# A change to a kernel

A Trainium2 kernel in Tile. Each change is traced through the code before it is run; then its result is given, and at the end why.

## The inputs

From the reference program:

~~~python
kernel_name = 'mk_cond_seq_d1_seqx_r2_45b632'
~~~

The reference program's inputs, by name, type and shape:

~~~text
x: float32 [2, 2048, 512]
cond_1024: float32 [2, 512]
L0_cond_Wqkv: float32 [512, 1536]
L0_cond_Wproj: float32 [512, 512]
L0_cond_bproj: float32 [512]
L0_cond_W1: float32 [512, 2048]
L0_cond_b1: float32 [2048]
L0_cond_W2: float32 [2048, 512]
L0_cond_b2: float32 [512]
L0_cond_g1: float32 [512]
L0_cond_be1: float32 [512]
L0_cond_g2: float32 [512]
L0_cond_be2: float32 [512]
L0_cond_Wada: float32 [512, 3072]
L0_cond_bada: float32 [3072]
~~~

## The kernel

This version passes the check below. Parts that the changes do not touch are left out, as marked.

~~~python
from contextlib import ExitStack
import concourse.bass as bass
import concourse.tile as tile
from concourse import mybir
from concourse._compat import with_exitstack
from concourse.masks import make_causal_mask, make_identity
F32 = mybir.dt.float32
F32R = mybir.dt.float32r
BF16 = mybir.dt.bfloat16
AF = mybir.ActivationFunctionType
ALU = mybir.AluOpType
AX = mybir.AxisListType
PSUM = bass.MemoryType.PSUM
DRAM = bass.MemoryType.DRAM
P = 128
H = 16
HD = 32
EPS = 1e-5
QB = 512
MT = 512
MASKED = -1e30
@with_exitstack
def dit_block_kernel(
    ctx: ExitStack,
    tc: tile.TileContext,
    x: bass.AP,
    cond: bass.AP,
    Wqkv: bass.AP,
    Wproj: bass.AP,
    bproj: bass.AP,
    W1: bass.AP,
    b1: bass.AP,
    W2: bass.AP,
    b2: bass.AP,
    g1: bass.AP,
    be1: bass.AP,
    g2: bass.AP,
    be2: bass.AP,
    Wada: bass.AP,
    bada: bass.AP,
    out: bass.AP,
):
    nc = tc.nc
    B, T, D = x.shape
    HID = W1.shape[1]
    C = D // P
    FC = HID // P
    NT = T // P
    HC = P // HD
    TQ = QB // P
    NQ = T // QB
    MTT = MT // P
    NG = T // MT
    LAG = 2
    E_BUFS = 12
    EE_BUFS = 12
    AHEAD = 3
    const = ctx.enter_context(tc.tile_pool(name="const", bufs=1))
    dram = ctx.enter_context(tc.tile_pool(name="scratch", bufs=1, space=DRAM))
    def pool(name, bufs=1, **kw):
        return tc.tile_pool(name=name, bufs=bufs, reuse_waits="tile", **kw)
    bp_cm = pool("batch")
    bp = bp_cm.__enter__()
    ident = const.tile([P, P], F32, tag="ident", name="ident")
    make_identity(nc, ident)
    causal = bp.tile([P, QB], F32, tag="causal", name="causal")
    nc.gpsimd.memset(causal[:, : QB - P], 0.0)
    make_causal_mask(nc, causal[:, QB - P :], mask_val=MASKED)
    ones = bp.tile([P, P], F32, tag="ones", name="ones")
    nc.gpsimd.memset(ones, 1.0)
    eps = const.tile([P, 1], F32, tag="eps", name="eps")
    nc.gpsimd.memset(eps, EPS)
    sel = bp.tile([P, P], F32R, tag="sel", name="sel")
    nc.vector.tensor_scalar(sel, ones, -1.0, None, ALU.mult)
    tmask = bp.tile([P, TQ + 1], F32, tag="tmask", name="tmask")
    nc.vector.tensor_reduce(
        tmask[:, :TQ],
        ident.rearrange("p (h t l) -> p t h l", h=HC, l=2)[:, :TQ],
        axis=AX.XY,
        op=ALU.add,
    )
    nc.vector.tensor_copy(tmask[:, TQ:], tmask[:, TQ - 1 : TQ])
    fold, mhl = [], []
    for n in range(2):
        f = bp.tile([P, QB + P], F32R, tag=f"fold{n}", name=f"fold{n}")
        fold.append(f)
    for n in range(AHEAD + 1):
        m = bp.tile([P, HC, HD], F32R, tag=f"mhl{n}", name=f"mhl{n}")
        nc.vector.memset(m.bitcast(F32), 0.0)
        mhl.append(m)
    pickc = const.tile([P, 2, B], F32, tag="pickc", name="pickc")
    pick = const.tile([P, 2, B, P], F32, tag="pick", name="pick")
    def picks():
        two = ident.rearrange("p (k r b) -> p k r b", k=2, r=2)[:, :, :, :B]
        nc.vector.tensor_tensor(pickc, two[:, 0], two[:, 1], ALU.add)
        nc.vector.tensor_copy(pick, pickc.unsqueeze(3).to_broadcast([P, 2, B, P]))
    first_sqrt = const.tile([P, 1], F32, tag="first", name="first")
    nc.scalar.activation(first_sqrt, eps, AF.Sqrt)
    cols = const.tile([P, 64], F32, tag="cols", name="cols")
    mod = const.tile([P, 6, C, B], F32, tag="mod", name="mod")
    modr = const.tile([P, D], F32, tag="modr", name="modr")
    nc.gpsimd.memset(modr, 0.0)
    a1 = const.tile([P, C, B], F32, tag="a1", name="a1")
    c1 = const.tile([P, C, B], F32, tag="c1", name="c1")
    a2 = const.tile([P, C, B], F32, tag="a2", name="a2")
    c2 = const.tile([P, C, B], F32, tag="c2", name="c2")
    mv1 = const.tile([P, B * NT, 2], F32, tag="mv1", name="mv1")
    rstd1 = const.tile([P, B * NT], F32, tag="rstd1", name="rstd1")
    mv2 = const.tile([P, B * NT, 2], F32, tag="mv2", name="mv2")
    rstd2 = const.tile([P, B * NT], F32, tag="rstd2", name="rstd2")
    bgate = bp.tile([P, D], F32, tag="bgate", name="bgate")
    n_cond = B * C
    r_g1 = n_cond
    r_be1, r_g2, r_be2 = r_g1 + C, r_g1 + 2 * C, r_g1 + 3 * C
    r_b1 = r_g1 + 4 * C
    r_b2 = r_b1 + FC
    n_rows = r_b2 + C
    qd = [
        [dram.tile([2, P, T], F32, tag=f"q{b}{c}", name=f"q{b}{c}") for c in range(C)]
        for b in range(B)
    ]
    kd = [
        [dram.tile([2, P, T], F32, tag=f"k{b}{c}", name=f"k{b}{c}") for c in range(C)]
        for b in range(B)
    ]
    n_early = (C - 1) * NQ
    sums_d, inv_d = [
        [dram.tile([C * NQ, HC, QB], F32, tag=f"{t}{b}", name=f"{t}{b}") for b in range(B)]
        for t in ("sum", "inv")
    ]
    wide_d = [
        [dram.tile([P, C, QB], F32, tag=f"wide{b}{i}", name=f"wide{b}{i}") for i in range(NQ)]
        for b in range(B)
    ]
    od = [
        [dram.tile([P, C, QB], F32, tag=f"o{b}{i}", name=f"o{b}{i}") for i in range(NQ)]
        for b in range(B)
    ]
    x1d = [
        dram.tile([P, D], F32, tag=f"x1d{n}", name=f"x1d{n}") for n in range(B * NT)
    ]
    w1d = [
        dram.tile([P, 7, C // 2, P], F32, tag=f"w1d{f}", name=f"w1d{f}")
        for f in range(FC // 2)
    ]
    w2d = dram.tile([P, FC // 2, 7, D // 2], F32, tag="w2d", name="w2d")
    def col(r, n):
        return cols[:, r : r + n]
    def x_rows(n):
        t0 = (n % NT) * P
        return x[n // NT, t0 : t0 + P, :]
    def mm(*args, **kw):
        return tc.keep_in_program_order(nc.tensor.matmul(*args, **kw))
    def act(ins):
        return tc.keep_in_program_order(ins)
    def transpose(dst, src):
        n = src.shape[0]
        return tc.keep_in_program_order(nc.tensor.transpose(dst, src, ident[:n, :n]))
    def stats(pool_, xt, n, mv, keep=False):
        st = pool_.tile([P, 6], F32, tag="stat", name="stat", bufs=2)
        ins = nc.vector.bn_stats(st, xt)
        if keep:
            act(ins)
        nc.vector.bn_aggr(mv[:, n, :], st)
    def inv_std(mv, rstd, lo, hi):
        nc.scalar.activation(rstd[:, lo:hi], mv[:, lo:hi, 1], AF.Sqrt, bias=eps)
        nc.vector.reciprocal(rstd[:, lo:hi], rstd[:, lo:hi])
    def rows_of(psum, r, b, tag):
        ps = psum.tile([P, D], F32, tag=tag, name="ps_rows")
        mm(ps, pick[:, r, b, :], modr, start=True, stop=True)
        return ps
    def transposed(pool_, psum, xts, n0, mv, rstd, a, c, b, dst):
        count = len(xts)
        per = 512 // (count * P)
        xns = []
        for t, xt in enumerate(xts):
            xn = pool_.tile([P, D], F32, tag="xn", name="xn", bufs=3)
# ... lines 178 to 180 left out
            )
            xns.append(xn)
        banks = []
        for cc in range(0, C, per):
            ps = psum.tile([P, per, count * P], F32, tag="mm", name="ps_xt")
            for ci in range(per):
                for t in range(count):
# ... lines 188 to 190 left out
                    )
            banks.append(ps)
        def modulate():
            for k in range(C):
                src = banks[k // per][:, k % per, :]
                if k % 2 == 0:
# ... lines 197 to 199 left out
                    )
                else:
                    nc.scalar.activation(
                        dst[:, k, :], src, AF.Identity,
                        bias=c[:, k, b : b + 1], scale=a[:, k, b : b + 1],
                    )
        return modulate
    units = []
    for c in range(C):
        order = range(NQ) if c == 0 else (0, 2, 1, 3)
        units += [(c, i) for i in order]
    last_order = [i for _, i in units[-NQ:]]
    def cost(w, masked):
        return w + 250 if masked else w + 190
    ps_s_cm = pool("ps_s", bufs=2, space=PSUM)
    ps_sp = ps_s_cm.__enter__()
    class Row:
        def __init__(self, b):
            self.b = b
            self.vv = bp.tile([P, NT, D], F32, tag="vv", name="vv")
            self.kst, self.qst, self.pools = {}, {}, {0: bp}
            self.at = 0
            self.todo = [
                (u, h, t, kb)
                for u, (_, i) in enumerate(units)
                for h in range(HC)
                for t in range(TQ)
                for kb in range(i + 1)
            ]
            self.mx = None
            self.spent = 0
            self.rows_made = 0
        def load_keys(self, c, g, n=1):
            tok = slice(g * MT, (g + n) * MT)
            if g == 0:
                self.kst[c] = self.pools[c % 2].tile(
                    [P, HC, T], F32R, tag=f"kst{c % 2}", name="kst"
                )
            for r in range(4):
                nc.sync.dma_start(
                    self.kst[c][r * HD : (r + 1) * HD, :, tok].bitcast(F32),
                    kd[self.b][c][r % 2, :, tok].rearrange("(h d) t -> d h t", d=HD),
                )
        def load_queries(self, u):
            c, i = units[u]
            t = bp.tile([P, HC, QB], F32R, tag="qst", name="qst", bufs=AHEAD + 1)
            for r in range(4):
                nc.sync.dma_start(
                    t[r * HD : (r + 1) * HD].bitcast(F32),
                    qd[self.b][c][r // 2, :, i * QB : (i + 1) * QB].rearrange(
                        "(h d) t -> d h t", d=HD
                    ),
                )
            self.qst[u] = t
        def load_sums(self, u0, u1):
            w = (u1 - u0) * HC * QB // P
            tag = "r" if u1 - u0 > 1 else "r1"
            self.r = bp.tile([P, w], F32, tag=tag, name="r")
            nc.sync.dma_start(self.r, self.flat(sums_d, u0, u1))
        def flat(self, d, u0, u1):
            d = d[self.b][u0:u1].rearrange("u h q -> (u h q)")
            return d.rearrange("(p f) -> p f", p=P)
        def invert(self, u0, u1):
            act(nc.vector.reciprocal(self.r, self.r))
            nc.sync.dma_start(self.flat(inv_d, u0, u1), self.r)
        def widen(self, u, dst=None):
            c, i = units[u]
            dst = wide_d[self.b][i][:, c, :] if dst is None else dst
            nc.sync.dma_start(
                dst,
                inv_d[self.b][u].unsqueeze(1).to_broadcast([HC, HD, QB]),
            )
        def inverses(self, u, n):
# ... lines 273 to 275 left out
            if (k, n) == (0, 2):
                self.load_sums(0, n_early)
            elif (k, n) == (1, 2):
                self.invert(0, n_early)
                self.early = sorted(
                    range(n_early), key=lambda v: last_order.index(units[v][1])
                )
            elif k and (k > 1 or n > 2) and self.early:
                self.widen(self.early.pop(0))
            if k and n == 3:
                self.load_sums(u - 1, u)
            elif k and n == 6:
                self.invert(u - 1, u)
                self.widen(u - 1)
        def old_queries(self):
            t = bp.tile([P, HC, QB], F32R, tag="qst", name="qst", bufs=AHEAD + 1)
            return t.bitcast(F32)
        def prefetch(self):
            st = bp.tile([P, HC, T], F32R, tag="kst0", name="kst")
# ... lines 295 to 298 left out
            ]
            self.xt_s = [st[:, (2 * C + n) * QB : (2 * C + n + 1) * QB] for n in range(TQ)]
            self.wproj = st[:, 3 * C * QB :].rearrange("p (c d) -> p c d", c=C)
            t = self.old_queries()
            self.next_s = [t[:, n, :] for n in range(TQ)]
            b = self.b
            nc.sync.dma_start(self.wproj, Wproj.rearrange("(c p) f -> p c f", p=P))
            nc.sync.dma_start(bgate, bproj.partition_broadcast(P))
            nc.sync.dma_start(self.at_s[0], od[b][last_order[0]])
            for t in range(TQ):
                nc.sync.dma_start(self.xt_s[t], x_rows(b * NT + last_order[0] * TQ + t))
            for t in range(TQ):
                if b + 1 < B:
                    nc.sync.dma_start(self.next_s[t], x_rows((b + 1) * NT + t))
                else:
                    nc.sync.dma_start(self.next_s[t], x1d[t])
            nc.sync.dma_start(self.at_s[1], od[b][last_order[1]])
        def prepare(self, n):
            if n == 3:
                self.prefetch()
            elif n == 5:
                ps = rows_of(ps_sp, 0, self.b, "s")
                self.rb_s = [self.old_queries() for _ in range(2)]
# ... lines 322 to 333 left out
        def width(self, u, h, t, kb):
            last = kb == units[u][1]
            return ((t + 1) * P if last else QB), last
        def bank(self, u, h, t, kb, s):
            c, i = units[u]
            w, last = self.width(u, h, t, kb)
            mx = self.mx
            mm(
# ... lines 342 to 346 left out
            )
            m = mx[:, h * TQ + t, kb : kb + 1]
            if last:
                junk = bp.tile([P, QB], BF16, tag="junk", name="junk")
# ... lines 351 to 353 left out
                )
            else:
                nc.vector.tensor_reduce(m, s[:, :w], axis=AX.X, op=ALU.max)
            self.spent += cost(w, last)
        def split(self, u, mx, s):
            hl = mhl[u % (AHEAD + 1)][:, :, : 2 * TQ].rearrange(
                "p h (t l) -> p h t l", l=2
            )
            mx = mx.rearrange("p (h t) n -> p h t n", h=HC)
            m = s[:, : HC * TQ].rearrange("p (h t) -> p h t", h=HC)
            nc.vector.tensor_reduce(m, mx, axis=AX.X, op=ALU.max)
            nc.vector.tensor_reduce(hl[:, :, :, 0], mx, axis=AX.X, op=ALU.max)
            nc.vector.tensor_tensor(
                hl[:, :, :, 1], m, hl[:, :, :, 0].bitcast(F32), ALU.subtract
            )
        def count(self, upto, last_unit):
            n, spent = 0, self.spent
            for item in self.todo:
                if item[0] > last_unit or spent >= upto:
                    break
                spent += cost(*self.width(*item))
                n += 1
            return n
        def score(self, n, borrow=None):
            for k in range(n):
                if borrow and k % 2 == 0:
                    s = borrow()
                else:
                    s = ps_sp.tile([P, QB], F32, tag="s", name="s")
                item = self.todo.pop(0)
                u = item[0]
                if self.mx is None:
                    self.mx = bp.tile(
                        [P, HC * TQ, units[u][1] + 1], F32, tag="mx", name="mx", bufs=3
                    )
                self.bank(*item, s)
                if not self.todo or self.todo[0][0] != u:
                    self.split(u, self.mx, s)
                    self.mx = None
                    self.at += 1
        def rows(self, u):
            assert u < self.at and u == self.rows_made
            self.rows_made += 1
            ps = ps_sp.tile([P, P], F32, tag="s", name="ps_m")
# ... lines 398 to 400 left out
            nc.vector.tensor_tensor(
                fold[u % 2].rearrange("p (t q) -> p t q", t=TQ + 1),
                ps.unsqueeze(1).to_broadcast([P, TQ + 1, P]),
                tmask.unsqueeze(2).to_broadcast([P, TQ + 1, P]),
                ALU.mult,
            )
    cum, spent = [], 0
    for _, i in units:
        spent += HC * sum(
            cost(QB, False) * i + cost((t + 1) * P, True) for t in range(TQ)
        )
        cum.append(spent)
    def attention_phase(row):
        b, vv, kst, qst = row.b, row.vv, row.kst, row.qst
        with pool(f"att{b}") as ap, pool(
            f"ps_st{b}", bufs=HC, space=PSUM
        ) as ps_stp, pool(f"ps_o{b}", space=PSUM) as ps_op:
            row.pools[1] = ap
            n_bank = [0]
            def scores_t(u, step, n):
                def st_bank():
                    n_bank[0] += u == len(units) - 1
                    if n_bank[0] % 6 >= HC:
                        return ps_sp.tile([P, QB], F32, tag="s", name="st")
                    return ps_stp.tile([P, QB], F32, tag="st", name="st")
                c, i = units[u]
                tiles = steps_of[u][step]
                q0 = tiles[0][1]
                w = sum(QB - q for _, q in tiles)
                sts, es = [], []
                for h in range(HC):
                    g = slice(h * HD, (h + 1) * HD)
                    st = st_bank()
                    mm(
                        st[:, :w], sel[g, :], fold[u % 2][g, q0 : q0 + w],
                        start=True, stop=False,
                    )
                    sts.append(st)
                for h in range(HC):
                    at = 0
                    for j, q in tiles:
                        mm(
                            sts[h][:, at : at + QB - q],
                            kst[c][:, h, j * P : (j + 1) * P],
                            qst[u][:, h, q:],
                            start=False, stop=at + QB - q == w,
                        )
                        at += QB - q
                    e = ap.tile([P, QB], F32, tag="e", name="e", bufs=E_BUFS)
                    act(nc.scalar.activation(e[:, :w], sts[h][:, :w], AF.Exp))
                    if tiles[0][0] >= i * TQ:
                        d = e.rearrange("p (t k) -> p t k", k=P)[:, 0 : TQ : TQ - 1, :]
                        d = d[:, : len(tiles), :]
                        act(
                            nc.gpsimd.affine_select(
                                d, d, pattern=[[0, len(tiles)], [1, P]],
                                compare_op=ALU.is_ge, fill=0.0,
                                base=0, channel_multiplier=-1,
                            )
                        )
                    es.append(e)
                    if h < 2 and n >= 3 or h >= HC - n and n < 3:
                        row.score(1)
                if n >= 3:
                    row.score(1, st_bank)
                    row.score(min(n, HC) - 3)
                return es, max(0, n - HC)
            def new_sums():
                return [
                    ap.tile([P, QB], F32, tag="ee", name="ee", bufs=EE_BUFS)
                    for _ in range(HC)
                ]
            def add(u, h, dst, x, y):
                engine = nc.vector if u == len(units) - 1 else nc.gpsimd
                act(engine.tensor_tensor(dst, x, y, ALU.add))
            def pair_sums(u, es0, es1):
                out = new_sums()
                for h in range(HC):
                    add(u, h, out[h], es0[h], es1[h])
                return out
            def four_sums(u, ee0, ee1, heads):
                for h in heads:
                    add(u, h, ee0[h], ee0[h], ee1[h])
            def products(dst, lhs, es, q0, at, first, last):
                for h in range(HC):
                    mm(
                        dst[h * HD : (h + 1) * HD, q0:], lhs(h),
                        es[h][:, at : at + QB - q0], start=first, stop=last,
                    )
            def finish(u, o, sm):
                c, i = units[u]
                ot = ap.tile([P, QB], F32, tag="ot", name="ot", bufs=2)
                act(nc.scalar.copy(ot, o))
                sums = ap.tile([P, QB], F32, tag="sums", name="sums", bufs=2)
                act(nc.scalar.copy(sums, sm))
                nc.sync.dma_start(sums_d[b][u], sums[0:P:HD, :])
                nc.sync.dma_start(od[b][i][:, c, :], ot)
            pending = []
            now = 0
            def flush(upto):
                while pending and pending[0][0] <= upto:
                    pending.pop(0)[1]()
            steps_of = [
                [[(j, 0)] for j in range(i * TQ + 1)]
                + [[(i * TQ + 1, P), (i * TQ + 3, 3 * P)], [(i * TQ + 2, 2 * P)]]
                for _, i in units
            ]
            weight = []
            for u, (c, i) in enumerate(units):
                for n, tiles in enumerate(steps_of[u]):
                    w = sum(QB - q for _, q in tiles)
                    weight.append(1250 + (12 if n < i * TQ else 14) * w // 2)
            starts = [sum(len(s) for s in steps_of[:u]) for u in range(len(units) + 1)]
            def due(u, step):
                rate, past = 0.0, weight[step]
                for v in range(u + 1, len(units)):
                    left = sum(weight[step : max(step + 1, starts[v] - 3)])
                    rate = max(rate, (cum[v] - row.spent) / left)
                return row.spent + rate * past
            for u, (c, i) in enumerate(units):
                if NQ <= u + AHEAD < len(units):
                    row.load_queries(u + AHEAD)
                if u % NQ == 0 and c + 1 < C:
                    row.load_keys(c + 1, 0, NG)
                steps = len(steps_of[u])
                for n_step, tiles in enumerate(steps_of[u]):
                    last = n_step == steps - 1
                    if n_step == 0:
                        summed, later = set(), []
                        o = ps_op.tile([P, QB], F32, tag="o", name="o")
                        sm = ps_op.tile([P, QB], F32, tag="sm", name="sm")
                    ready = row.at
                    n = row.count(
                        due(u, starts[u] + n_step) - QB // 2, u + AHEAD - (n_step < 2)
                    )
                    es, rest = scores_t(u, n_step, n)
                    rest = len(row.todo) - rest
                    make_rows = False
                    if u + 1 < len(units) and row.rows_made == u + 1:
                        if last:
                            row.score(row.count(cum[-1], u + 1))
                        make_rows = last or (ready > u + 1 and n_step >= 1)
                    row.inverses(u, n_step)
                    if u == len(units) - 1:
                        row.prepare(n_step)
                    flush(now)
                    if make_rows:
                        row.rows(u + 1)
                    row.score(max(0, len(row.todo) - rest))
                    def tile_by_tile(dst, lhs, es, tiles, first, last):
                        at = 0
                        for n, (j, q) in enumerate(tiles):
                            products(
                                dst, lambda h: lhs(j, h), es, q, at,
                                first and n == 0, last and n == len(tiles) - 1,
                            )
                            at += QB - q
                    def values(es=es, tiles=tiles, c=c, o=o, first=n_step == 0, last=last):
                        tile_by_tile(
                            o,
                            lambda j, h: vv[:, j, (c * HC + h) * HD : (c * HC + h + 1) * HD],
                            es, tiles, first, last,
                        )
                    def row_sums(es, last, tiles=((0, 0),), sm=sm, summed=summed):
                        first = not summed
                        summed.add(len(summed))
                        tile_by_tile(sm, lambda j, h: ones[:, :HD], es, tiles, first, last)
                    if later:
                        four_sums(u, *later.pop(0))
                    pending.append((now + LAG, values))
                    if n_step >= i * TQ:
                        pending.append(
                            (
                                now + LAG,
                                lambda f=row_sums, es=es, tiles=tiles, last=last: f(
                                    es, last, tiles
                                ),
                            )
                        )
                    elif n_step % 2 == 0:
                        even = es
                    else:
                        ee = pair_sums(u, even, es)
                        if n_step % 4 == 1:
                            ee0 = ee
                        else:
                            end = n_step + 1 == i * TQ
                            for heads in ([(0, 1), (2, 3)] if end else [range(HC)]):
                                later.append((ee0, ee, heads))
                            pending.append(
                                (
                                    now + LAG + 2 + end,
                                    lambda f=row_sums, ee=ee0: f(ee, False),
                                )
                            )
                    if last:
                        pending.append((now + LAG, lambda u=u, o=o, sm=sm: finish(u, o, sm)))
                    pending.sort(key=lambda p: p[0])
                    now += 1
            flush(now + LAG)
    class Qkv:
        def __init__(self, row, qp, psum):
            self.row, self.qp, self.psum = row, qp, psum
            self.xts, self.xmT = {}, {}
            self.w = qp.tile([P, C, 3 * D], F32, tag="wqkv", name="wqkv")
        def load_x(self, g):
            xts = []
            for t in range(MTT):
                xt = self.qp.tile([P, D], F32, tag="x", name="x", bufs=4)
                nc.sync.dma_start(xt, x_rows(self.row.b * NT + g * MTT + t))
                xts.append(xt)
            self.xts[g] = xts
        def load_w(self, queue):
            w_v = Wqkv.rearrange("(c p) f -> p c f", p=P)
            for f in range(0, 3 * D, D):
                act(queue.dma_start(self.w[:, :, f : f + D], w_v[:, :, f : f + D]))
        def stats(self, g, t, keep=False):
            n0 = self.row.b * NT + g * MTT
            stats(self.qp, self.xts[g][t], n0 + t, mv1, keep)
            if t == MTT - 1:
                inv_std(mv1, rstd1, n0, n0 + MTT)
        def norm(self, g, j):
            b = self.row.b
            if j == 0:
                if g > b:
                    for t in range(MTT):
                        self.stats(g, t)
                self.xmT[g] = self.qp.tile([P, C, MT], F32, tag="xmT", name="xmT", bufs=2)
            return transposed(
                self.qp, self.psum, self.xts[g][2 * j : 2 * j + 2],
                b * NT + g * MTT + 2 * j, mv1, rstd1, a1, c1, b,
                self.xmT[g][:, :, j * 2 * P : (j + 1) * 2 * P],
            )
        def group(self, g, hp, between, among):
            row, w, psum = self.row, self.w, self.psum
            b, xmT = row.b, self.xmT[g]
            tok = slice(g * MT, (g + 1) * MT)
            n = 0
            for f in range(C):
                for which in range(2):
                    ps = psum.tile([P, MT], F32, tag="mm", name="ps_qk")
                    w0 = which * D + f * P
                    for k in range(C):
                        mm(
                            ps, w[:, k, w0 : w0 + P], xmT[:, k, :],
                            start=(k == 0), stop=(k == C - 1),
                        )
                        among(n, k)
                    hl = hp.tile([P, 2, MT], F32R, tag="hl", name="hl", bufs=2)
                    scale = HD**-0.5 if which == 0 else 1.0
                    nc.scalar.activation(hl[:, 0, :], ps, AF.Copy, scale=scale)
                    nc.vector.scalar_tensor_tensor(
                        hl[:, 1, :], ps, scale, hl[:, 0, :].bitcast(F32),
                        ALU.mult, ALU.subtract,
                    )
                    dst = (qd if which == 0 else kd)[b][f]
                    nc.sync.dma_start(
                        dst[:, :, tok].rearrange("l p t -> p l t"), hl.bitcast(F32)
                    )
                    between(n)
                    n += 1
                if f == 0:
                    row.load_keys(0, g)
                    row.load_queries(g)
            for t in range(MTT):
                ps = psum.tile([P, D], F32, tag="mm", name="ps_v")
                for k in range(C):
# ... lines 668 to 675 left out
        def run(self, hp, also):
            row = self.row
            for g in range(NG):
                def between(n):
                    if g + 1 < NG:
                        if n == 0 and g + 1 not in self.xts:
                            self.load_x(g + 1)
                        if n in (5, 8):
                            self.norm(g + 1, n // 8)()
                    also(g, n)
                def among(n, k):
                    if g > 0 and n >= 2:
                        past = 4 * (n - 2) + k + 1
                        if g == 1:
                            row.score(row.count(cum[0] * past / 40, 0))
                        else:
                            past += 40 * (g - 2)
                            row.score(
                                row.count(
                                    cum[0] + (cum[2] - cum[0]) * past / 80,
                                    1 if g == 2 and n < 7 else 2,
                                )
                            )
# ... lines 699 to 703 left out
    class Quarters:
        def __init__(self):
            self.rooms, self.more_rooms, self.at = [], None, 0
            self.to = []
        def quarters(self, f):
# ... lines 709 to 722 left out
        def store(self):
            while self.to:
                dst, w = self.to.pop()
                nc.gpsimd.dma_start(dst, w)
        def step(self):
            self.store()
            f, self.at = self.at, self.at + 1
            if f >= FC:
                return
            if not self.rooms:
                self.rooms = self.more_rooms()
            w = self.rooms.pop(0).rearrange("p (n c d) -> p n c d", n=7, d=P)
            for n, src in zip((2, 1, 6, 5), self.quarters(f)):
                nc.gpsimd.dma_start(w[:, n], src)
# ... lines 737 to 744 left out
            if f < FC // 2:
                self.to.append((w1d[f], w))
            else:
                self.to.append(
                    (w2d[:, f - FC // 2], w.rearrange("p n c d -> p n (c d)"))
                )
    def project_phase(row, psum, between):
        b = row.b
        with pool(f"proj{b}") as pp:
            n = 0
            ats = list(row.at_s)
            rbs = {1: row.rb_s[1], 2: row.old_queries(), 3: row.rb_s[0]}
            rows_x = [b * NT + i * TQ + t for i in last_order for t in range(TQ)]
            xts = list(row.xt_s)
            def tokens(upto):
                while len(xts) < min(upto, NT):
                    xt = pp.tile([P, D], F32, tag="xt", name="xt", bufs=6)
                    nc.sync.dma_start(xt, x_rows(rows_x[len(xts)]))
                    xts.append(xt)
            row.load_sums(len(units) - 1, len(units))
            tokens(TQ + 6)
            for k, i in enumerate(last_order):
                if k in (0, 1):
                    at = pp.tile([P, C, QB], F32, tag="at", name="at", bufs=2)
                    nc.sync.dma_start(at, od[b][last_order[k + 2]])
                    ats.append(at)
                at = ats[k]
                for t in range(TQ):
                    if n == 0:
# ... lines 774 to 776 left out
                        )
                    elif n == 3:
                        row.invert(len(units) - 1, len(units))
                    elif n == 4:
                        row.widen(len(units) - 1, rbs[3][:, C - 1, :])
                    tokens(n + 6)
                    nt, xt = rows_x[n], xts[n]
                    act(nc.gpsimd.tensor_tensor(xt, xt, bgate, ALU.add))
                    ps = psum.tile([P, D], F32, tag="mm", name="ps_o")
# ... lines 786 to 804 left out
    ) as ps_mm:
        rows = wp.tile([n_rows, P], F32, tag="rows", name="rows")
# ... lines 807 to 818 left out
        def load_wada(s0, s1):
            w = wp.tile([P, 2, C, D], F32, tag="wada", name="wada")
            if s0 % 3 == 2:
                mr = modr
            else:
                mr = wp.tile([P, D], F32, tag="mr", name="mr")
# ... lines 825 to 838 left out
        ps_c = ps_mm.tile([P, n_rows], F32, tag="mm", name="ps_c")
        transpose(ps_c, rows)
        nc.vector.tensor_copy(cols[:, :n_rows], ps_c)
        sc = wp.tile([P, C, HD], F32, tag="sc", name="sc")
        nc.vector.memset(sc, 0.0)
        def modulation(s0):
            w, mr = wada.pop(s0)
            ps = ps_sp.tile([P, D], F32, tag="s", name="ps_mod")
            for k in range(C // 2):
# ... lines 848 to 858 left out
            ps_t = ps_sp.tile([P, C, 2, B], F32, tag="s", name="ps_modt")
# ... lines 860 to 865 left out
        def scale_shift(a, c, r_g, r_be, shift, scale):
            for dst, r in ((a, r_g), (c, r_be)):
                nc.vector.scalar_tensor_tensor(
                    dst, mod[:, scale], 1.0,
                    col(r, C).unsqueeze(2).to_broadcast([P, C, B]),
                    ALU.add, ALU.mult,
                )
            nc.vector.tensor_tensor(c, c, mod[:, shift], ALU.add)
# ... lines 874 to 886 left out
        def also(g, n):
            if g == NG - 1 and n % 2 == 0:
                quarters.step()
            if g == 0 and n == 2:
                load_wada(2, 5)
            elif g == 1 and n == 3:
                modulation(2)
                load_wada(3, 4)
            elif g == 2 and n == 3:
                modulation(3)
                scale_shift(a2, c2, r_g2, r_be2, 3, 4)
        quarters = Quarters()
        with pool("hl0") as hp:
            def rooms():
                w = wp.tile([P, 2 * C * D], F32, tag="wada", name="w7")
                return [w[:, k * piece : (k + 1) * piece] for k in range(2)]
# ... lines 903 to 907 left out
    with pool("qkv1") as qp, pool("ps_qkv1", bufs=6, space=PSUM) as ps_mm:
        qkv = Qkv(row, qp, ps_mm)
        qkv.xts[0] = first.next_s
        def between(n):
            if n == 6:
                qkv.load_w(nc.gpsimd)
            if n < MTT:
                qkv.stats(0, n, True)
            if n in (5, 8):
                qkv.norm(0, n // 8)()
            if n == 8:
                qkv.load_x(1)
            if n >= NT - MTT:
                qkv.stats(1, n - (NT - MTT), True)
        project_phase(first, ps_mm, between)
        def also(g, n):
            if n % 4 == 1:
                quarters.step()
        with pool("hl1") as hp:
            quarters.more_rooms = lambda: [
                hp.tile([P, piece], F32, tag="w7", name="w7", bufs=2)
# ... lines 929 to 932 left out
    attention_phase(row)
    ps_s_cm.__exit__(None, None, None)
    NM = B * T // (2 * MT)
    HF = FC // 2
    HK = C // 2
    with ExitStack() as mlp:
# ... lines 939 to 941 left out
        xm = wp.tile([P, C, 2, MT], F32, tag="xm", name="xm")
        sx = wp.tile([P, 5, HK, MT], F32, tag="sx", name="sx")
        def ln_t(m, g, j, xts):
            half = MT // 2
            n0 = (2 * m + g) * MTT + 2 * j
            transposed(
                wp, ps_mm, xts, n0, mv2, rstd2, a2, c2, n0 // NT,
                xm[:, :, g, j * half : (j + 1) * half],
            )()
        def token_sums():
            b11, b12 = xm[:, :HK, 0], xm[:, :HK, 1]
            b21, b22 = xm[:, HK:, 0], xm[:, HK:, 1]
            for n, x, y, op in (
                (0, b11, b22, ALU.add),
                (1, b21, b11, ALU.subtract),
                (2, b12, b22, ALU.subtract),
                (3, b11, b12, ALU.add),
                (4, b21, b22, ALU.add),
            ):
                nc.vector.tensor_tensor(sx[:, n], x, y, op)
        def load_w1(f):
            w = wp.tile([P, HF * 2 * P], F32, tag="w7", name="w7", bufs=2)
            w = w[:, : 7 * HK * P].rearrange("p (n k d) -> p n k d", n=7, k=HK)
            nc.sync.dma_start(w, w1d[f])
            return w
        def load_w2(n):
            w = wp.tile([P, HF * 2 * P], F32, tag="w7", name="w7", bufs=2)
            w = w.rearrange("p (f d) -> p f d", f=HF)
            nc.sync.dma_start(w, w2d[:, :, n])
            return w
        gb = wp.tile([P, C, B], F32, tag="gb", name="gb")
        gbias = wp.tile([P, C, B], F32, tag="gbias", name="gbias")
        def gate_columns():
            ps = ps_op.tile([P, C, B], F32, tag="o", name="ps_g")
            for k in range(C):
                mm(
                    ps[:, k], modr[:, k * P : (k + 1) * P], pickc[:, 1],
                    start=True, stop=True,
                )
            nc.vector.tensor_copy(gb, ps)
            nc.vector.tensor_tensor(
                gbias, gb, col(r_b2, C).unsqueeze(2).to_broadcast([P, C, B]), ALU.mult
            )
# ... lines 985 to 998 left out
        w7 = [load_w1(f) for f in range(2)]
        bp_cm.__exit__(None, None, None)
        mp = mlp.enter_context(pool("mlp", bufs=2))
        def combine(dst, x, y, op):
            nc.vector.tensor_tensor(dst, x, y, op)
        def spare():
            return mp.tile([P, MT], F32, tag="c", name="c", bufs=8)
        def copied(ps):
            c = spare()
            nc.scalar.copy(c, ps)
            return c
        def hidden(f, w, h):
            def product(n, x):
                ps = ps_mm.tile([P, MT], F32, tag="mm", name="ps_h")
                for k in range(HK):
                    mm(ps, w[:, n, k, :], x[:, k], start=k == 0, stop=k == HK - 1)
                return ps
            def hid(g, chunk):
                return h[g][chunk // 4][:, chunk % 4, :]
            def gelu(g, chunk):
                d = hid(g, chunk)
                nc.scalar.activation(d, d, AF.Gelu, bias=col(r_b1 + chunk, 1))
# ... lines 1021 to 1038 left out
        def tail(m, h, yt, w2s, between, among):
            b = m * 2 * MT // T
            yt += [
                [
                    mp.tile([P, MT], F32, tag="yt", name="yt", bufs=2 * C)
# ... lines 1044 to 1047 left out
            def hid(g, half, f):
                return h[g][(half * HF + f) // 4][:, f % 4, :]
            def products(n, operand, each):
                w = w2s.pop(0)
                xs = [operand(f) for f in range(HF)]
                for dd in range(HK):
                    ps = ps_mm.tile([P, MT], F32, tag="mm", name="ps_y")
                    for f in range(HF):
                        among(n, dd, f)
                        mm(
                            ps, w[:, f, dd * P : (dd + 1) * P], xs[f],
                            start=f == 0, stop=f == HF - 1,
                        )
                    each(dd, ps)
                between(n)
                if n + 2 < 7:
                    w2s.append(load_w2(ORDER[n + 2]))
                else:
                    w7.append(load_w1(n + 2 - 7))
            def summed(x, y, op):
                tiles = []
                for f in range(0, HF, 2):
                    t = mp.tile([P, 2, MT], F32, tag="sh", name="sh", bufs=5)
                    a, b_ = [
                        h[g][(half * HF + f) // 4][:, f % 4 : f % 4 + 2, :]
                        for g, half in (x, y)
                    ]
                    nc.vector.tensor_tensor(t, a, b_, op)
                    tiles.append(t)
                return lambda f: tiles[f // 2][:, f % 2, :]
            def done(chunk, g):
                nc.scalar.activation(
                    yt[chunk][g], yt[chunk][g], AF.Identity,
                    bias=gbias[:, chunk, b : b + 1], scale=gb[:, chunk, b : b + 1],
                )
            c2s, c5s, us, vs = [{} for _ in range(4)]
            def p2(dd, ps):
                c2s[dd] = copied(ps)
            def p5(dd, ps):
                c5s[dd] = copied(ps)
            def p4(dd, ps):
                combine(yt[HK + dd][0], c2s[dd], ps, ALU.add)
                done(HK + dd, 0)
                us[dd] = spare()
                combine(us[dd], ps, c5s[dd], ALU.subtract)
            def p3(dd, ps):
                combine(yt[dd][1], c5s[dd], ps, ALU.add)
                done(dd, 1)
                vs[dd] = spare()
                combine(vs[dd], ps, c2s[dd], ALU.subtract)
            def p1(dd, ps):
                combine(vs[dd], vs[dd], ps, ALU.add)
                combine(us[dd], us[dd], ps, ALU.add)
            def p6(dd, ps):
                combine(yt[HK + dd][1], vs[dd], ps, ALU.add)
                done(HK + dd, 1)
            def p7(dd, ps):
                combine(yt[dd][0], us[dd], ps, ALU.subtract)
                done(dd, 0)
            b11, b12, b21, b22 = (0, 0), (1, 0), (0, 1), (1, 1)
            products(0, lambda f: hid(0, 0, f), p2)
            products(1, lambda f: hid(1, 1, f), p5)
            products(2, summed(b21, b11, ALU.subtract), p4)
            products(3, summed(b12, b22, ALU.subtract), p3)
            products(4, summed(b11, b22, ALU.add), p1)
            products(5, summed(b11, b12, ALU.add), p6)
            products(6, summed(b21, b22, ALU.add), p7)
        ORDER = (4, 3, 1, 2, 0, 5, 6)
        def residual(m, g, tag):
            xts = []
            for t in range(MTT):
                xt = mp.tile([P, D], F32, tag=tag, name=tag, bufs=MTT)
                nc.sync.dma_start(xt, x1d[(2 * m + g) * MTT + t])
                xts.append(xt)
            return xts
        def rows_out(m, yt, g, xts, parts, last):
            for t in range(MTT):
                ps = ps_op.tile([P, D], F32, tag="o", name="ps_o")
                for lo, hi in parts:
                    for k in range(lo, hi):
                        transpose(
# ... lines 1129 to 1131 left out
                    nc.vector.tensor_tensor(xts[t][:, d], ps[:, d], xts[t][:, d], ALU.add)
                if last:
                    n = (2 * m + g) * MTT + t
                    t0 = (n % NT) * P
                    nc.sync.dma_start(out[n // NT, t0 : t0 + P, :], xts[t])
        ready = None
        for m in range(NM):
            h = [
                [
                    mp.tile([P, 4, MT], F32, tag="h4", name="h4", bufs=2 * FC // 4)
# ... lines 1142 to 1146 left out
            for f in range(HF):
                hidden(f, w7.pop(0), h)
                if f + 2 < HF:
                    w7.append(load_w1(f + 2))
                else:
                    w2s.append(load_w2(ORDER[f + 2 - HF]))
                if ready and f in (1, 2):
                    rows_out(m - 1, ready, f - 1, res, [(0, C)], True)
                if ready and f < 2:
                    res = residual(m - 1, f, "xr")
            yt = []
            if m + 1 < NM:
                def load_pair(n):
                    xts = []
                    for k in range(2):
                        x1 = mp.tile([P, D], F32, tag="x1", name="x1", bufs=4)
                        nc.sync.dma_start(x1, x1d[2 * (m + 1) * MTT + 2 * n + k])
                        xts.append(x1)
                    return xts
                coming = [load_pair(0)]
                def between(n):
                    if n < MTT:
                        if n + 1 < MTT:
                            coming.append(load_pair(n + 1))
                        ln_t(m + 1, n // 2, n % 2, coming.pop(0))
                    if n == MTT:
                        token_sums()
                def among(n, dd, f):
                    pass
            else:
                res = [residual(m, 0, "x1"), residual(m, 1, "xr")]
                def between(n):
                    pass
                def among(n, dd, f):
                    if n == 6 and f == HF // 2:
                        if dd == 0:
                            rows_out(m, yt, 1, res[1], [(0, C)], True)
                        else:
                            rows_out(m, yt, 0, res[0], [(0, 1), (HK, C)], False)
            tail(m, h, yt, w2s, between, among)
            ready = yt
        rows_out(m, yt, 0, res[0], [(1, HK)], True)
_INS = [
# ... lines 1190 to 1193 left out
_OUTS = [((2, 2048, 512), "float32")]
def kernel(**inputs):
# ... lines 1196 to 1199 left out
    from concourse.bass_utils import run_bass_kernel_spmd as _run
    nc = _bacc.Bacc("TRN2", target_bir_lowering=False, num_devices=1)
    arrays, args = {}, []
    for name in _INS:
        a = _np.ascontiguousarray(inputs[name])
        arrays[f"in_{name}_dram"] = a
        args.append(
            nc.dram_tensor(
# ... lines 1208 to 1210 left out
    for i, (shape, dtype) in enumerate(_OUTS):
        dt = _mybir.dt.from_np(_np.dtype(dtype))
        args.append(nc.dram_tensor(f"out_{i}_dram", shape, dt, kind="ExternalOutput").ap())
# ... lines 1214 to 1218 left out
~~~

## The check

Each version is built for the chip and then run in the instruction-level simulator with its race detector on. The run must end, and the outputs must be finite and agree with the reference within bounds. A version can fail by a data race, a semaphore race, a deadlock, NaN or inf, wrong values, a read of memory that it has not written, or a refusal by the build. The simulator fills memory that was never written with NaN and refuses most reads of bytes that still belong to an earlier tile. Tile gives a tile its slot at its first write; tiles of one tag take their slots in the order in which the code first writes them, while other ready work may be reordered; a deadlock over slots is found when the kernel is built.

## Change 1, to the kernel above

~~~diff
--- before.py
+++ after.py
@@ -52,7 +52,7 @@
     MTT = MT // P
     NG = T // MT
     LAG = 2
-    E_BUFS = 12
+    E_BUFS = 16
     EE_BUFS = 12
     AHEAD = 3
     const = ctx.enter_context(tc.tile_pool(name="const", bufs=1))
@@ -478,7 +478,7 @@
                 for h in range(HC):
                     add(u, h, out[h], es0[h], es1[h])
                 return out
-            def four_sums(u, ee0, ee1, heads):
+            def add_to(u, ee0, ee1, heads):
                 for h in heads:
                     add(u, h, ee0[h], ee0[h], ee1[h])
             def products(dst, lhs, es, q0, at, first, last):
@@ -527,6 +527,8 @@
                     last = n_step == steps - 1
                     if n_step == 0:
                         summed, later = set(), []
+                        chained = 0 < i and u < len(units) - 1
+                        chain_of = {2: 4, 3: 3}.get(i, 2) if chained else 2
                         o = ps_op.tile([P, QB], F32, tag="o", name="o")
                         sm = ps_op.tile([P, QB], F32, tag="sm", name="sm")
                     ready = row.at
@@ -566,12 +568,14 @@
                         summed.add(len(summed))
                         tile_by_tile(sm, lambda j, h: ones[:, :HD], es, tiles, first, last)
                     if later:
-                        four_sums(u, *later.pop(0))
+                        add_to(u, *later.pop(0))
                     pending.append((now + LAG, values))
-                    if n_step >= i * TQ:
+                    if n_step == i * TQ and chained:
+                        later.append((chain, es, range(HC)))
+                    elif n_step >= i * TQ:
                         pending.append(
                             (
-                                now + LAG,
+                                now + LAG + (chained and not last),
                                 lambda f=row_sums, es=es, tiles=tiles, last=last: f(
                                     es, last, tiles
                                 ),
@@ -581,18 +585,23 @@
                         even = es
                     else:
                         ee = pair_sums(u, even, es)
-                        if n_step % 4 == 1:
-                            ee0 = ee
+                        k = n_step // 2 % chain_of
+                        if k == 0:
+                            chain = ee
                         else:
                             end = n_step + 1 == i * TQ
-                            for heads in ([(0, 1), (2, 3)] if end else [range(HC)]):
-                                later.append((ee0, ee, heads))
-                            pending.append(
-                                (
-                                    now + LAG + 2 + end,
-                                    lambda f=row_sums, ee=ee0: f(ee, False),
+                            parts = [range(HC)]
+                            if end and not chained:
+                                parts = [(0, 1), (2, 3)]
+                            for heads in parts:
+                                later.append((chain, ee, heads))
+                            if k == chain_of - 1:
+                                pending.append(
+                                    (
+                                        now + LAG + 2 + end,
+                                        lambda f=row_sums, ee=chain: f(ee, False),
+                                    )
                                 )
-                            )
                     if last:
                         pending.append((now + LAG, lambda u=u, o=o, sm=sm: finish(u, o, sm)))
                     pending.sort(key=lambda p: p[0])
~~~

### Trace

1. The diff in order.
   - `E_BUFS = 12` to 16: tag `e` in pool `att{b}`, four more slots of [P, 512] F32.
   - `four_sums` renamed `add_to`.
   - New per-unit `chained` and `chain_of`.
   - The call site uses `add_to`.
   - At `n_step == i * TQ` a chained unit queues `(chain, es, range(HC))` in `later` instead of a `row_sums`; the other diagonal steps get `+ (chained and not last)`.
   - Pair sums are grouped by `chain_of`, with one `row_sums` per chain (tag `ee`, PSUM tile `sm`).

2. Constants. `_OUTS` gives B=2, T=2048, D=512, so C=4, NT=16, HC=4, TQ=4, NQ=4. There are 16 units. A unit has i*4+3 steps, numbered from time N. Unit 15 has i=3 and is not chained.

3. Names. `chain` is set at n_step 1 (k=0) of every unit with i>0, before n_step 3 or `i * TQ` reads it. Units with i=0 have `chained` False and take the `elif`. `four_sums` has one printed caller, which is renamed. `ee=chain` is bound as a default, so a later rebinding does not reach it. Closed.

4. Chains at i=1 (chain_of 2).
   - Step 1 sets chain A. Step 3 queues (A, B) and puts `row_sums(A)` at N+3+5=N+8.
   - Step 4 pops (A, B), then queues (A, es). Step 5 pops that, so both adds are issued before N+8.
   - Step 5's own row sums are due at N+5+3=N+8. Step 6 is last, so its values, row sums and `finish` are due at N+8.
   - The sort is stable, so A comes first with `first` True over all 512 columns, then the narrow step 5, then step 6 with stop, then `finish`. Without the extra 1, step 5 would start the group from column 128; the new term closes that.

5. i=2 (chain_of 4): steps 1, 3, 5, 7 give k=0..3. The sum is due at N+12, the diagonal add is at step 9, and steps 9 and 10 are due at N+12. i=3 (chain_of 3): the first chain is summed at N+5+4=N+9, the second at N+11+5=N+16. The diagonal is added at step 13, and the tails and `finish` come at N+16. `later` is empty at each unit's end. Unit 15 keeps k = n//2 % 2, the old grouping, with the two-part split. The values are right.

6. Diagonal operand: the tile (i*TQ, 0) has q=0, so w=512 and all columns of `e` are written. `affine_select` masks block 0 before the GpSimd add, both under `act`. All operands are SBUF F32, legal for GpSimd. Tile orders this dependency with its semaphores.

7. Do `e` slots block? Step s takes 4. The delayed row sums read them in `flush` at s+3, after that step's `scores_t` has written its own four. With 12 slots, the Exp of s+3 would need slots of s while their reader is later in PE order. With 16, step s+3 uses the slots of s-1, and s+4 comes after the flush. No cycle, which is why the constant rose.

8. Do `ee` slots block? There are three sets of four. At i=2, A stays live from step 1 to N+12. B is released by its add at step 4 and C at step 6, so D at step 7 needs a slot other than A's. Slots come from the free pool, and B's are free. The live count is at most two or three sets. No cycle is shown on that allocation.

9. `sm` and `o` have one buffer. `finish` of a unit falls at next-unit step 1 (N'+1), and the next writes to them fall at N'+2 or later. Closed.

10. Space: 4 × 2048 = 8192 more bytes per partition, so the attention phase is added up. Open pools: `const`, `batch`, `att{b}`.
    - `const`: ident 512, eps 4, first 4, pickc 16, pick 2048, cols 256, mod 192, modr 2048, a1/c1/a2/c2 128, mv1+mv2 512, rstd1+rstd2 256. Sum 5976.
    - `batch`, small: causal 2048, ones 512, sel 512, tmask 20, fold 2×2560=5120, mhl 4×512=2048, bgate 2048, mx 3×256=768, r 768, r1 64, junk 1024. Sum 14932.
    - `batch`, large: vv 16×512×4=32768, qst 4×8192=32768, kst0 4×2048×4=32768. Sum 98304.
    - `att`: kst1 32768, e 16×2048=32768, ee 12×2048=24576, ot 4096, sums 4096. Sum 98304.
    - Total 5976+14932+98304+98304 = 217516 bytes.

11. The limit: the Trainium skill's SBUF page gives 224 KiB active less 16 KiB of DMA descriptor scratch, about 208 KiB = 212992 bytes. The total is over by 4524 bytes. Before the change it was 209324, under by 3668, which agrees with the passing version. Padding and any tile on left-out lines can only add.

12. Could any tag be absent at this point? vv, kst0 and qst belong to `batch`, which stays open until the MLP; `load_keys` puts odd c in `att`. `r1` and `junk` are used within attention. Dropping a few small tags could not recover 4524 bytes unless fold or both of causal and bgate went too, and those are in use (causal's reader is partly left out, but it is written at the start). All are separate tags, so none share bytes.

13. Weighing. The dataflow of the chains, the PSUM order and the `e` rotation hold. The one finding is the pool total: the four extra `e` slots push the attention phase past usable SBUF, whatever the schedule, and it is met at build. The remaining doubt is the exact size of the reserve, which the page gives as approximate. The forecast is a refusal for lack of space.

Verdict before the run: the build refuses it (chance of passing: 27 in 100).

### Result

The version was refused by the build.

~~~text
ValueError: Not enough space for pool "att0" with 96 kb per partition, max_allocated=0 in MemoryType.SB. There was 91.34375 kb per partition left
  Pool allocated at kernel.py:415
  line 1224, in kernel: dit_block_kernel(tc, *args)
~~~

## Trying a fix

Step 10 found this: its 98304 bytes for `att` are the message's 96 kb for "att0", against 91.34375 kb left. `E_BUFS = 16` added 8 kb. At 12 it needs 88 kb, but then step 7's longer-lived tail tiles must go, by summing the chain one step earlier.

~~~diff
--- before.py
+++ after.py
@@ -53,5 +53,5 @@
     NG = T // MT
     LAG = 2
-    E_BUFS = 16
+    E_BUFS = 12
     EE_BUFS = 12
     AHEAD = 3
@@ -576,5 +576,5 @@
                         pending.append(
                             (
-                                now + LAG + (chained and not last),
+                                now + LAG,
                                 lambda f=row_sums, es=es, tiles=tiles, last=last: f(
                                     es, last, tiles
@@ -599,5 +599,5 @@
                                 pending.append(
                                     (
-                                        now + LAG + 2 + end,
+                                        now + LAG + 2 + (end and not chained),
                                         lambda f=row_sums, ee=chain: f(ee, False),
                                     )
~~~

`att0` falls to 88 kb. Closing chains are due at N+7, N+11 and N+15, after their diagonal adds are issued, and are queued before the narrow tail due then, so the full-width sum still starts `sm`. Each `e` tile is last read by two steps later, as before the change. The remaining risk is `ee`: with i=2 the first set outlives two others, which needs slots taken from the free ones rather than in rotation. Chance of passing: 82 in 100.

The patched version passed the check.

The run confirms that 88 kb fits and that the earlier chain sums keep values and order right; the patched version was not run on a chip. The patch cures the fault, and of its three edits only `E_BUFS = 12` changes the size of `att0`; the other two change only when sums are issued. It gives up the four extra `e` slots, one step between the diagonal add and its sum, and the one-step delay of the narrow row sums. "must go" is untested: no run kept the delay with 12 slots. `EE_BUFS` is another place to mend.

## Why change 1 failed

The rule comes from the message: a pool's slots, summed over its tags, must fit the bytes left when it opens. Before the change `att0` took 90112 bytes of the 93536 left, and that margin of 3424 protected the kernel; the change spent 8192. The refusal is of the pool's size, so no order of its instructions could avoid it.

On a chip. The build refuses this version, so no program exists and nothing reaches a chip.

The trace in hindsight. Right cause: steps 10 and 11 decided it. False, step 11: "over by 4524 bytes" and "under by 3668"; the message gives 4768 over and 3424 spare. The 244 bytes are likely in part padding, which the step allowed for. False, step 12: "could not recover 4524 bytes unless fold or both of causal and bgate went too"; `mhl`, `junk`, `mx` and `r` alone make 4608. Step 7's "which is why the constant rose" is a guess. The message gives the bytes left but not the reserve, so the exact size of the reserve stays open; the refusal does not depend on it. The patched version ran the chains of steps 4 and 5 with earlier sums, and the twelve `ee` slots of step 8.

To carry over. When a change raises a `bufs`, adds a tag or enlarges a tag's largest tile, add up that pool's tags and every pool still open in bytes per partition, and compare with the usable SBUF.
